# A change to a kernel

A Trainium2 kernel in raw Bass. Each change is traced through the code before it is run; then its result is given, and at the end why.

## The inputs

From the reference program:

~~~python
kernel_name = 'mk_seq_postln_d1_jaxref_r4_eec7fc'
_drawn_inputs = setup_inputs
def setup_inputs(seed: int=0):
    np.random.seed(seed)
    _w = jnp.asarray
    def _L0_attn_setup():
        import jax, jax.numpy as jnp
        import numpy as np
        B, T, C = (2, 512, 256)
        N_HEAD = 16
        HEAD_DIM = C // N_HEAD
        ATTN_MODE = 'local'
        LOCAL_ATTN_CTX = 64
        def build_mask(n, attn_mode, local_attn_ctx):
            i = jnp.arange(n)[:, None]
            j = jnp.arange(n)[None, :]
            causal = j <= i
            if attn_mode == 'all':
                return causal
            if attn_mode == 'local':
                return causal & (j >= i - local_attn_ctx)
            if attn_mode == 'strided':
                return causal & (j % local_attn_ctx == 0)
            raise ValueError(attn_mode)
        key = jax.random.key(seed)
        k1, k2, k3 = jax.random.split(key, 3)
        s = 0.02
        return {'x': jax.random.normal(k1, (B, T, C), dtype=jnp.float32), 'W_attn': jax.random.normal(k2, (C, 3 * C), dtype=jnp.float32) * s, 'b_attn': jnp.zeros((3 * C,), dtype=jnp.float32), 'W_proj': jax.random.normal(k3, (C, C), dtype=jnp.float32) * s, 'b_proj': jnp.zeros((C,), dtype=jnp.float32)}
    _L0_attn_in = _L0_attn_setup()
    def _L0_ffn_setup():
        import jax, jax.numpy as jnp
        import numpy as np
        LN_EPS = 1e-12
        key = jax.random.key(seed)
        ks = jax.random.split(key, 8)
        B, S, H, I, E = (4, 512, 256, 1024, 8)
        sH = 1.0 / np.sqrt(H)
        sI = 1.0 / np.sqrt(I)
        return {'hidden_states': jax.random.normal(ks[0], (B, S, H), dtype=jnp.float32), 'Wr': jax.random.uniform(ks[1], (E, H), jnp.float32, -sH, sH), 'W1': jax.random.uniform(ks[2], (E, H, I), jnp.float32, -sH, sH), 'b1': jax.random.uniform(ks[3], (E, I), jnp.float32, -sH, sH), 'Wo': jax.random.uniform(ks[4], (I, H), jnp.float32, -sI, sI), 'bo': jax.random.uniform(ks[5], (H,), jnp.float32, -sI, sI), 'gamma': jnp.ones((H,), jnp.float32), 'beta': jnp.zeros((H,), jnp.float32)}
    _L0_ffn_in = _L0_ffn_setup()
    _d = {'L0_attn_x': _L0_attn_in['x'], 'L0_attn_W_attn': _L0_attn_in['W_attn'], 'L0_attn_b_attn': _L0_attn_in['b_attn'], 'L0_attn_W_proj': _L0_attn_in['W_proj'], 'L0_attn_b_proj': _L0_attn_in['b_proj'], 'L0_ffn_Wr': _L0_ffn_in['Wr'], 'L0_ffn_W1': _L0_ffn_in['W1'], 'L0_ffn_b1': _L0_ffn_in['b1'], 'L0_ffn_Wo': _L0_ffn_in['Wo'], 'L0_ffn_bo': _L0_ffn_in['bo'], 'L0_ffn_gamma': _L0_ffn_in['gamma'], 'L0_ffn_beta': _L0_ffn_in['beta']}
    _x0 = _d['L0_attn_x']
    _d['L0_attn_x'] = jax.random.normal(jax.random.fold_in(jax.random.key(seed), 1), (2, 2048, 256), dtype=_x0.dtype)
    del _x0
    return _d
def setup_inputs(seed=0):
    import zlib
    import numpy as np
    out = dict(_drawn_inputs(seed))
    spreads = {'L0_attn_b_attn': (0.0, 0.1),
     'L0_attn_b_proj': (0.0, 0.1),
     'L0_ffn_gamma': (1.0, 0.2),
     'L0_ffn_beta': (0.0, 0.1)}
    factors = {'L0_attn_W_attn': 3.177, 'L0_ffn_b1': 8.0, 'L0_ffn_bo': 5.907}
    for name, (base, spread) in spreads.items():
        noise = np.random.default_rng([zlib.crc32(name.encode()), seed]).standard_normal(out[name].shape)
        drawn = base * np.exp(spread * noise) if base else spread * noise
        out[name] = jnp.asarray(drawn.astype(out[name].dtype))
    for name, factor in factors.items():
        out[name] = (out[name] * factor).astype(out[name].dtype)
    return out
~~~

## The kernel

This version passes the check below. Parts that the changes do not touch are left out, as marked.

~~~python
import concourse.bass as bass
from concourse import mybir
from contextlib import ExitStack
def attention_then_routed_ffn(
    nc: bass.Bass,
    x: bass.AP,
    w_attn: bass.AP,
    b_attn: bass.AP,
    w_proj: bass.AP,
    b_proj: bass.AP,
    w_router: bass.AP,
    w1: bass.AP,
    b1: bass.AP,
    w_out: bass.AP,
    b_out: bass.AP,
    gamma: bass.AP,
    beta: bass.AP,
    out: bass.AP,
):
    f32, f16, bf16 = mybir.dt.float32, mybir.dt.float16, mybir.dt.bfloat16
    i32 = mybir.dt.int32
    ALU = mybir.AluOpType
    ACT = mybir.ActivationFunctionType
    AX = mybir.AxisListType
    P = 128
    B, T, C = x.shape
    E, _, I = w1.shape
    N = B * T
    HEADS = 16
    HD = C // HEADS
    BLK = 64
    SCALE = float(HD) ** -0.5
    TILES = N // P
    SEQ = T // P
    CC = C // P
    PAIRS = HEADS // 2
    STRIPS = PAIRS // CC
    UNITS_T = CC * 2
    STACK = 3 * HD
    MROWS = STACK + BLK
    ALIGNED = 96
    LEAD = 4
    VRING = 4
    VW = 3 * HD
    IC = I // P
    SLOT_TILES = TILES + E - 1
    REGION = N + P
    SLOTS = E * REGION + (E - 1) * P
    W_UP = 64.0
    W_DOWN = 1.0 / W_UP
    EPS_OUTER, EPS_FFN = 1e-5, 1e-12
    ONE, MASKED = 32768.0, -65504.0
    SHUT = -1e30
    ROW = C + 1
    NO_TOKEN = 1 << 20
    UNITS = E * CC
    assert UNITS * 2 == TILES and TILES % 2 == 0 and SLOT_TILES % 2 == 1 and LEAD % 2 == 0 and SEQ % 2 == 0
    x_rows = x.rearrange("b (t p) c -> (b t) p c", p=P)
    out_rows = out.rearrange("b t c -> (b t) c")
    w1_units = w1.rearrange("e (k p) i -> (e k) p i", p=P)
    slots = nc.dram_tensor("slots", [SLOTS, ROW], f32, kind="Internal").ap()
    qk_s = nc.dram_tensor("qk_s", [2, C, 3, BLK + N], f16, kind="Internal").ap()
    PARTS = ((0, 0, 1), (0, 1, 0))
    def wait(eng, sem, count):
        if not isinstance(count, int) or count > 0:
            eng.wait_ge(sem, count)
    ctx = ExitStack()
    with ctx:
        def sb(name, shape, dt):
            return ctx.enter_context(nc.sbuf_tensor(name, shape, dt))
        def sem(name):
            return ctx.enter_context(nc.semaphore(name))
# ... lines 73 to 77 left out
        w1s = [sb(f"w1_{s}", [P, UNITS, I], f16) for s in ("hi", "lo")]
        w1_in = sb("w1_in", [P, I], f32)
# ... lines 80 to 93 left out
        ident = sb("ident", [P, P], f32)
        ident_b = sb("ident_b", [P, P], bf16)
        shut = sb("shut", [1, P], bf16)
        zpad = sb("zpad", [P, BLK], f16)
        sel = sb("sel", [P, 2 * UNITS_T, 32], f32)
        spread = sb("spread", [P, UNITS_T, P], f32)
        before = sb("before", [P, P], bf16)
        ones_b = sb("ones_b", [P, P], bf16)
        fill = sb("fill", [P, ROW], f32)
# ... lines 103 to 106 left out
        qk = [[sb(f"qk{k}_{s}", [P, 2, CC, 2 * P], f16) for s in ("hi", "lo")] for k in range(2)]
        qs = [sb(f"qs{k}", [P, HEADS, 2 * P], f16) for k in range(2)]
        ks = [sb(f"ks{k}", [P, 2, HEADS, 2 * P], f16) for k in range(2)]
        v_odd = [sb(f"v_odd{k}", [P, PAIRS, VW], f32) for k in range(VRING)]
        v_even = [sb(f"v_even{k}", [P, PAIRS, VW], f32) for k in range(VRING)]
        mx = [sb(f"mx{k}", [P, P - ALIGNED], bf16) for k in range(2)]
        probs = sb("probs", [P, UNITS_T, STRIPS, 2, BLK], f32)
        stage = probs[:, :, :, :, :].rearrange("p u i e q -> p (u i e q)").bitcast(f16)
        mask_w = stage[0:BLK, 0:2 * P]
        ident_w = stage[0:BLK, 2 * P:4 * P]
        choose = w1s[0][0:2 * PAIRS, UNITS // 2:UNITS // 2 + 4, :].rearrange("p u i -> p (u i)")\
            .rearrange("p (b c i n) -> p b c i n", b=2, c=CC, i=STRIPS)
        rden = sb("rden", [P, BLK], f32)
        rdenT = sb("rdenT", [P, UNITS_T, BLK], f32)
        att = sb("att", [P, UNITS_T, BLK], f32)
# ... lines 122 to 156 left out
        base = sb("base", [1, SLOT_TILES], i32)
# ... lines 158 to 179 left out
        ps = ctx.enter_context(nc.psum_tensor("ps", [P, 8, 512], f32))
        def ps_x(t):
            return ps[:, 0 if t >= LEAD else 4 + t % 2, 0:CC * P].rearrange("p (k t) -> p k t", k=CC)
        def ps_qk(t):
            return ps[:, 6 if t < LEAD and t % 2 else 0, :].rearrange("p (w m t) -> p w m t", w=2, m=CC)
# ... lines 185 to 191 left out
        ps_rden = ps[:, 7, 0:UNITS_T * BLK].rearrange("p (u q) -> p u q", u=UNITS_T)
        ps_lg = ps[:, 7, 0:E]
        ps_rank = ps[:, 7, 0:2 * E]
        ps_mx = ps[0:P - ALIGNED, 2, 0:P // 2].bitcast(bf16)
        ps_h = [ps[:, 2 * k:2 * k + 2, :] for k in range(2)]
        ps_y = [ps[:, 4 + k, 0:C] for k in range(2)]
        ps_sx = [ps[:, 6 + k, 0:CC * P].rearrange("p (k t) -> p k t", k=CC) for k in range(2)]
        qk_w_ld, v_w_ld, attn_w_ld = sem("qk_w_ld"), sem("v_w_ld"), sem("attn_w_ld")
        small_ld, ffn_w_ld = sem("small_ld"), sem("ffn_w_ld")
        xin_ld = [sem(f"xin_ld{k}") for k in range(3)]
        xres_ld = [sem(f"xres_ld{k}") for k in range(2)]
        zpad_st = sem("zpad_st")
        rows_st = [sem(f"rows_st{k}") for k in range(2)]
        qk_st = [sem(f"qk_st{k}") for k in range(2)]
        stack_ld = [sem(f"stack_ld{k}") for k in range(2)]
        vtop_ld = [sem(f"vtop_ld{k}") for k in range(2)]
        vlow_ld = [sem(f"vlow_ld{k}") for k in range(2)]
        w1_ld = [sem(f"w1_ld{k}") for k in range(2)]
        fill_st, pad_st, pad2_st = sem("fill_st"), sem("pad_st"), sem("pad2_st")
        disp_st = [sem(f"disp_st{k}") for k in range(2)]
        consts_done, consts_step, masks_done, zeros_done = sem("consts_done"), sem("consts_step"), sem("masks_done"), sem("zeros_done")
        ident_done, bqk_clear, choose_done = sem("ident_done"), sem("bqk_clear"), sem("choose_done")
        whi_done, wlo_done, bvup_done = sem("whi_done"), sem("wlo_done"), sem("bvup_done")
        setupT_done, setupT_out = sem("setupT_done"), sem("setupT_out")
        xT_done, xh_done, xl_done = sem("xT_done"), sem("xh_done"), sem("xl_done")
        qk_done, qkh_done, qkl_done = sem("qk_done"), sem("qkh_done"), sem("qkl_done")
        v_done, v_out = sem("v_done"), sem("v_out")
        s_done, mx_done, mxT_done, mxT_out = sem("s_done"), sem("mx_done"), sem("mxT_done"), sem("mxT_out")
# ... lines 220 to 226 left out
        w1h_done, w1l_done = sem("w1h_done"), sem("w1l_done")
# ... lines 228 to 241 left out
        xbo_done, xbe_done = sem("xbo_done"), sem("xbe_done")
        out_st = [sem(f"out_st{k}") for k in range(2)]
        QK_LOADS, ATTN_LOADS, SMALL_LOADS, FFN_LOADS = 2, 3, 2, 4
        QK_STORES, STACK_LOADS, ROW_STORES = 6, 3, 4
        N_CONSTS = 1
        def apart(eng):
            eng.wait_ge(attn_w_ld, 16 * ATTN_LOADS)
        def a_tile(t):
            return 0 <= t < TILES
        def upto(t):
            return min(t + 1, TILES)
        FIRST, LAST = -LEAD, TILES + 3
        def unit(step):
            return step % CC, step // CC, 2 * (step % CC) + step // CC
        def turned(it):
            if it < 0:
                return range(min(it + LEAD + (it > FIRST), LEAD), min(it + LEAD + 2, LEAD))
            return range(it + LEAD, min(it + LEAD + 1, TILES))
        WO_AT, WO_PIECES = 8, 4
        def wo_piece(it):
            n = it - WO_AT
            return slice(n * IC // WO_PIECES, (n + 1) * IC // WO_PIECES) if 0 <= n < WO_PIECES else None
        def first_block(t, b):
            return b == 0 and t % SEQ == 0
        def walk_slots(body):
            last = SLOT_TILES - 1
            for j in range(-2, last + 2):
                body(j, j % 2, j // 2, j + 2 <= last, 0 <= j + 1 <= last, 0 <= j <= last, 0 <= j - 1 <= last)
        block = ctx.enter_context(nc.Block())
        @block.sync
        def _(sp):
            sp.dma_start(xin[0][:, :], x_rows[0]).then_inc(xin_ld[0], 16)
# ... lines 274 to 278 left out
            sp.dma_start(wa_in[:, :, 2 * C:3 * C], w_attn_in[:, :, 2 * C:3 * C]).then_inc(v_w_ld, 16)
            sp.dma_start(bv[:, :], b_attn[2 * C:3 * C].unsqueeze(0).broadcast_to([P, C])).then_inc(attn_w_ld, 16)
            sp.dma_start(wp_in, w_proj.rearrange("(k p) n -> p k n", p=P)).then_inc(attn_w_ld, 16)
            sp.dma_start(bp[:, :], b_proj.unsqueeze(0).broadcast_to([P, C])).then_inc(attn_w_ld, 16)
            sp.wait_ge(zeros_done, 1)
            sp.dma_start(qk_s[1, :, :, 0:BLK].rearrange("f j n -> (f j) n").rearrange("(m p) n -> p m n", p=P),
                         zpad[:, :].unsqueeze(1).broadcast_to([P, 3 * C // P, BLK])).then_inc(zpad_st, 16)
            def constant_rows(k):
                sp.dma_start(qs[k][STACK:MROWS, :, :], ident_w.unsqueeze(1).broadcast_to([BLK, HEADS, 2 * P]))\
                    .then_inc(rows_st[k], 16)
                heads = ks[k][:, :, :, :].rearrange("p b h n -> p (b h) n")
                sp.dma_start(heads[STACK:MROWS], mask_w.unsqueeze(1).broadcast_to([BLK, 2 * HEADS, 2 * P]))\
                    .then_inc(rows_st[k], 16)
                for t in range(2):
                    sp.dma_start(heads[MROWS:P, :, t * P:(t + 1) * P],
                                 choose.rearrange("p b c i (e n) -> p (b c i e) n", e=2)).then_inc(rows_st[k], 16)
            sp.wait_ge(masks_done, 1)
            sp.wait_ge(choose_done, 2)
            constant_rows(0)
            def stacks(g):
                k, at = g % 2, BLK + 2 * P * g
                if g == 0:
                    sp.wait_ge(zpad_st, 16)
                sp.wait_ge(qk_st[k], 16 * QK_STORES * (g // 2 + 1))
                wait(sp, st_done, 4 * (2 * g - 2))
                rows = qk_s.rearrange("w (h d) j n -> w (d j) h n", d=HD)
                sp.dma_start(qs[k][0:STACK, :, :], rows[0, :, :, at:at + 2 * P]).then_inc(stack_ld[k], 16)
                for b in range(2):
                    to = at - BLK * (1 - b)
                    sp.dma_start(ks[k][0:STACK, b, :, :], rows[1, :, :, to:to + 2 * P]).then_inc(stack_ld[k], 16)
            for it in range(FIRST, LAST + 1):
                m = it
                if a_tile(m):
# ... lines 312 to 342 left out
                n = it + LEAD
                if n % 2 == 1 and a_tile(n):
                    g = n // 2
                    at = BLK + 2 * P * g
                    for part in range(2):
                        sp.wait_ge(qkl_done if part else qkh_done, n + 1)
                        for w in range(2):
                            for term in range(3):
                                if PARTS[w][term] == part:
                                    sp.dma_start(qk_s[w, :, term, at:at + 2 * P].rearrange("(m p) n -> p m n", p=P),
                                                 qk[g % 2][part][:, w, :, :]).then_inc(qk_st[g % 2], 16)
            sp.wait_ge(pads_known, 1)
            for e in range(E // 2):
                at = sp.value_load(pad_at[0:1, e:e + 1], min_val=0, max_val=SLOTS - P)
                sp.dma_start(slots[bass.ds(at, P), :], fill[:, :]).then_inc(pad_st, 16)
            sp.wait_ge(bases_known, 1)
            def rows_of(j, first, last):
                at = sp.value_load(base[0:1, bass.ds(j, 1)], min_val=0, max_val=SLOTS - P)
                return slots[bass.ds(at, P), first:last]
# ... lines 362 to 371 left out
            def loads(j, p, hf):
                if not isinstance(j, int) or j + 3 < SLOT_TILES:
                    src = rows_of(j + 3, 0, C)
                    sp.wait_ge(sT_done, j + 2)
                    sp.dma_start(xa[1 - p], src).then_inc(xa_ld[1 - p], 16)
                if not isinstance(j, int) or j + 1 < SLOT_TILES:
                    src = rows_of(j + 1, 0, C)
                    wait(sp, xbe_done, j)
                    sp.dma_start(xr[1 - p], src).then_inc(xr_ld[1 - p], 16)
                src = rows_of(j, C - 1, ROW)
                wait(sp, number_out, j - 1)
                sp.dma_start(token[p][:, :], src).then_inc(token_ld[p], 16)
# ... lines 384 to 388 left out
        def _(pool):
            step = [0]
            def link(ins):
                step[0] += 1
                ins.then_inc(consts_step, 1)
                pool.wait_ge(consts_step, step[0])
            nc.gpsimd.memset(ones16[:, :], 1.0)
            link(nc.gpsimd.memset(ident[:, :], 0.0))
            nc.gpsimd.affine_select(out=ident[:, :], in_=ident[:, :], compare_op=ALU.not_equal, fill=1.0,
                                    base=0, pattern=[[-1, P]], channel_multiplier=1).then_inc(ident_done, 1)
            nc.gpsimd.memset(bqk[:, :], 0.0).then_inc(bqk_clear, 1)
            pool.wait_ge(bqk_clear, 1)
            link(nc.gpsimd.memset(mask_w, 0.0))
            for sign, base in ((1, 0), (-1, BLK)):
                link(nc.gpsimd.affine_select(
                    out=mask_w.rearrange("p (t k) -> p t k", k=P), in_=mask_w.rearrange("p (t k) -> p t k", k=P),
                    compare_op=ALU.is_ge, fill=MASKED, base=base, pattern=[[0, 2], [sign, P]], channel_multiplier=-sign))
            link(nc.gpsimd.memset(ident_w, 0.0))
            link(nc.gpsimd.affine_select(
                out=ident_w.rearrange("p (t k) -> p t k", k=BLK), in_=ident_w.rearrange("p (t k) -> p t k", k=BLK),
                compare_op=ALU.not_equal, fill=ONE, base=0, pattern=[[0, 4], [-1, BLK]], channel_multiplier=1))
            nc.gpsimd.memset(zero[:, :], 0.0).then_inc(masks_done, 1)
            pool.wait_ge(masks_done, 1)
            link(nc.gpsimd.tensor_copy(ident_b[:, :], ident[:, :]))
            link(nc.gpsimd.memset(shut[:, :], 0.0))
# ... lines 414 to 454 left out
                           allow_small_or_imprecise_dtypes=True)
            nc.gpsimd.iota(tile_no[:, :, :], pattern=[[1, SLOT_TILES], [0, E]], base=0,
                           channel_multiplier=0, allow_small_or_imprecise_dtypes=True).then_inc(consts_done, 1)
            pool.wait_ge(attn_w_ld, 16 * ATTN_LOADS)
            for it in range(FIRST, LAST + 1):
                n = it - 4
                if a_tile(n):
# ... lines 462 to 531 left out
        def _(act):
# ... lines 533 to 538 left out
            for it in range(FIRST, LAST + 1):
                def exps(step):
                    u = unit(step)[2]
                    if it == step == 0:
                        for k in range(2):
                            act.wait_ge(rows_st[k], 16 * ROW_STORES)
                    act.wait_ge(st_done, 4 * it + step + 1)
                    wait(act, pv_done, 4 * it + step - 3)
                    nc.scalar.activation(probs[:, u, :, :, :], ps_t[step % 2].rearrange("p (i e q) -> p i e q", i=STRIPS, e=2),
                                         ACT.Exp, scale=SCALE).then_inc(exp_done, 1)
                def maxima_rows(b):
                    q = qs[it // 2 % 2][ALIGNED:P, :, it % 2 * P + b * BLK:it % 2 * P + b * BLK + BLK]
                    nc.scalar.activation(q.rearrange("p (h e) n -> p h e n", e=2),
                                         ps_mx.rearrange("p (e n) -> p e n", e=2).unsqueeze(1)
                                         .broadcast_to([P - ALIGNED, PAIRS, 2, BLK]),
                                         ACT.Copy, scale=1.0 / ONE).then_inc(mxT_out, 1)
                new, old, routed = it + LEAD, it - 2, it - 3
                for t in turned(it):
# ... lines 557 to 578 left out
                        .then_inc(whi_done, 1)
                cur = a_tile(it)
                if cur:
                    piece, cols = it // 2, slice(it % 2 * I // 2, (it % 2 + 1) * I // 2)
                    act.wait_ge(w1_ld[it % 2], 16 * (it // 2 + 1))
                    nc.scalar.activation(w1s[0][:, piece, cols], w1_in[:, cols], ACT.Copy, scale=W_UP)\
                        .then_inc(w1h_done, 1)
                    act.wait_ge(mxT_done, it + 1)
                    maxima_rows(0)
                    maxima_rows(1)
# ... lines 589 to 602 left out
                if cur:
                    exps(2)
                    exps(3)
                if a_tile(old):
                    act.wait_ge(x1T_done, old + 1)
                    wait(act, lg_done, old)
                    nc.scalar.activation(x1T[:, :, :], ps_x1, ACT.Copy).then_inc(x1T_out, 1)
            def body3(j, p, hf, load, up, down, norm):
                if load:
# ... lines 612 to 636 left out
            walk_slots(body3)
        @block.vector
        def _(dve):
            nc.vector.memset(zpad[:, :], 0.0).then_inc(zeros_done, 1)
            dve.wait_ge(ident_done, 1)
            for b in range(2):
                rows = ident[0:2 * PAIRS, 0:2 * PAIRS].rearrange("p (c b i) -> p c b i", c=CC, b=2)[:, :, b, :]
                nc.vector.tensor_scalar(choose[:, b, :, :, :], rows.unsqueeze(3).broadcast_to([2 * PAIRS, CC, STRIPS, 2 * P]),
                                        -ONE, None, ALU.mult).then_inc(choose_done, 1)
            dve.wait_ge(whi_done, 1)
            for k in range(CC):
                nc.vector.scalar_tensor_tensor(wa[1][:, k, 0:2 * C], wa_in[:, k, 0:2 * C], W_UP, wa[0][:, k, 0:2 * C],
# ... lines 649 to 652 left out
            for it in range(FIRST, LAST + 1):
                def maxima(step):
                    if not a_tile(it):
                        return
                    u = unit(step)[2]
                    dve.wait_ge(s_done, 4 * it + step + 1)
                    wait(dve, mxT_done, it - 1)
                    at = MROWS - ALIGNED + STRIPS * u
                    nc.vector.tensor_reduce(mx[it % 2][:, at:at + STRIPS],
                                            ps_s[step % 2].rearrange("p (i k) -> p i k", k=P), AX.X, ALU.max)\
                        .then_inc(mx_done, 1)
# ... lines 664 to 716 left out
                    wait(dve, rank_done, routed)
                    nc.vector.tensor_scalar(onehot[:, :], desc[:, :], first[:, :], None, ALU.is_equal)\
                        .then_inc(onehot_done, 1)
                if a_tile(it):
                    piece, cols = it // 2, slice(it % 2 * I // 2, (it % 2 + 1) * I // 2)
                    dve.wait_ge(w1h_done, it + 1)
                    nc.vector.scalar_tensor_tensor(w1s[1][:, piece, cols], w1_in[:, cols], W_UP,
                                                   w1s[0][:, piece, cols], ALU.mult, ALU.subtract)\
                        .then_inc(w1l_done, 1)
# ... lines 726 to 751 left out
                    wait(dve, disp_st[routed % 2], 16 * (routed // 2))
                    nc.vector.tensor_copy(slot_of[routed % 2][:, :], slot_f[:, :]).then_inc(slot_done, 1)
                if it == FIRST + 1:
                    dve.wait_ge(whi_done, 3)
                    for k in range(CC):
                        last = nc.vector.scalar_tensor_tensor(wa[1][:, k, 2 * C:3 * C], wa_in[:, k, 2 * C:3 * C], W_UP,
                                                              wa[0][:, k, 2 * C:3 * C], ALU.mult, ALU.subtract)
# ... lines 759 to 768 left out
            def link(ins):
                step[0] += 1
                ins.then_inc(table_step, 1)
                dve.wait_ge(table_step, step[0])
# ... lines 773 to 791 left out
                def split(j, buf, half):
                    a, b = half * IC // 2, (half + 1) * IC // 2
                    dve.wait_ge(hh_done, 2 * j + 1 + half)
                    wait(dve, ffn_done, j - 1)
                    nc.vector.tensor_tensor(h[buf][1][:, a:b, :], g[buf][:, a:b, :], h[buf][0][:, a:b, :],
                                            ALU.subtract).then_inc(hl_done, 1)
# ... lines 798 to 847 left out
        def _(pe):
            mm = nc.tensor.matmul
            def product(dst, left, right, start=True, stop=True):
                terms = [(l, r) for k in range(len(left)) for l, r in
                         ((left[k][0], right[k][0]), (left[k][1], right[k][0]), (left[k][0], right[k][1]))]
                for n, (l, r) in enumerate(terms):
                    last = mm(dst, l, r, start=start and n == 0, stop=stop and n == len(terms) - 1)
                return last
            def queries(t, c, i, e, b):
                return qs[t // 2 % 2][:, 2 * (STRIPS * c + i) + e, t % 2 * P + b * BLK:t % 2 * P + b * BLK + BLK]
            def keys(t, c, i, e, b):
                return ks[t // 2 % 2][:, b, 2 * (STRIPS * c + i) + e, t % 2 * P:t % 2 * P + P]
            pe.wait_ge(ident_done, 1)
            for it in range(FIRST, LAST + 1):
                def scores(step):
                    if not a_tile(it):
                        return
                    c, b, u = unit(step)
                    if step == 0:
                        pe.wait_ge(stack_ld[it // 2 % 2], 16 * STACK_LOADS * (it // 4 + 1))
                        wait(pe, mxT_out, 2 * it)
                    if it in (0, 2) and step == 0:
                        pe.wait_ge(rows_st[it // 2], 16 * ROW_STORES)
                    wait(pe, mx_done, 4 * it + step - 1)
                    first = first_block(it, b)
                    if first:
                        mm(ps_s[step % 2].rearrange("p (i k) -> p i k", i=STRIPS), ones_b[0:1, :],
                           shut[:, :].unsqueeze(1).broadcast_to([1, STRIPS, P]),
                           start=True, stop=False, skip_group_check=True)
                    for i in range(STRIPS):
                        for e in range(2):
                            last = mm(ps_s[step % 2][BLK * e:BLK * e + BLK, i * P:(i + 1) * P],
                                      queries(it, c, i, e, b)[0:MROWS], keys(it, c, i, e, b)[0:MROWS],
                                      start=i == 0 and not first, stop=i == STRIPS - 1,
                                      tile_position=(0, BLK * e), skip_group_check=True)
                    last.then_inc(s_done, 1)
# ... lines 884 to 964 left out
                            [(wa[0][:, k, 2 * C:3 * C], wa[1][:, k, 2 * C:3 * C]) for k in range(CC)]).then_inc(v_done, 1)
                if a_tile(it):
                    pe.wait_ge(mx_done, 4 * it + 4)
                    nc.tensor.transpose(ps_mx, mx[it % 2][:, :], ident_b[:, :]).then_inc(mxT_done, 1)
                if a_tile(done):
                    pe.wait_ge(rden_done, done + 1)
                    wait(pe, lg_out, routed + 1)
                    for u in range(UNITS_T):
# ... lines 973 to 1012 left out
            TURNS = 17
# ... lines 1014 to 1023 left out
                def weights(s, k, ic):
                    return w1s[s][:, bass.ds(e * CC + k, 1), ic * P:(ic + 1) * P].rearrange("p a i -> p (a i)")
                if down:
                    wait(pe, y2_done, j - 1)
                def output(first, last):
                    for n in range(first, last):
                        ic, (hs, ws) = n // 3, ((0, 0), (1, 0), (0, 1))[n % 3]
                        if n in (0, 3 * IC // 2):
                            pe.wait_ge(hl_done, 2 * j + 1 + (n > 0))
                        ins = mm(ps_y[p], h[p][hs][:, ic, :], wo[ws][:, ic, :], start=n == 0, stop=n == 3 * IC - 1)
                        if n == 3 * IC - 1:
                            ins.then_inc(ffn_done, 1)
# ... lines 1036 to 1055 left out
_INS = ['L0_attn_x', 'L0_attn_W_attn', 'L0_attn_b_attn', 'L0_attn_W_proj', 'L0_attn_b_proj', 'L0_ffn_Wr',
        'L0_ffn_W1', 'L0_ffn_b1', 'L0_ffn_Wo', 'L0_ffn_bo', 'L0_ffn_gamma', 'L0_ffn_beta']
_OUTS = [((2, 2048, 256), 'float32')]
def kernel(**inputs):
# ... lines 1060 to 1065 left out
    for name in _INS:
        a = _np.ascontiguousarray(inputs[name])
        arrays[f"in_{name}_dram"] = a
        args.append(nc.dram_tensor(f"in_{name}_dram", a.shape, _mybir.dt.from_np(a.dtype), kind="ExternalInput").ap())
    for i, (shape, dtype) in enumerate(_OUTS):
        dt = _mybir.dt.from_np(_np.dtype(dtype))
        args.append(nc.dram_tensor(f"out_{i}_dram", shape, dt, kind="ExternalOutput").ap())
# ... lines 1073 to 1077 left out
~~~

## The check

Each version is built for the chip and then run in the instruction-level simulator with its race detector on. The run must end, and the outputs must be finite and agree with the reference within bounds. A version can fail by a data race, a semaphore race, a deadlock, NaN or inf, wrong values, a read of memory that it has not written, or a refusal by the build. The simulator fills memory that was never written with NaN and refuses most reads of bytes that still belong to an earlier tile.

## Change 1, to the kernel above

~~~diff
--- before.py
+++ after.py
@@ -59,7 +59,7 @@
     out_rows = out.rearrange("b t c -> (b t) c")
     w1_units = w1.rearrange("e (k p) i -> (e k) p i", p=P)
     slots = nc.dram_tensor("slots", [SLOTS, ROW], f32, kind="Internal").ap()
-    qk_s = nc.dram_tensor("qk_s", [2, C, 3, BLK + N], f16, kind="Internal").ap()
+    qk_s = nc.dram_tensor("qk_s", [2, TILES // 2, P, 3, CC, 2 * P], f16, kind="Internal").ap()
     PARTS = ((0, 0, 1), (0, 1, 0))
     def wait(eng, sem, count):
         if not isinstance(count, int) or count > 0:
@@ -94,7 +94,6 @@
         ident = sb("ident", [P, P], f32)
         ident_b = sb("ident_b", [P, P], bf16)
         shut = sb("shut", [1, P], bf16)
-        zpad = sb("zpad", [P, BLK], f16)
         sel = sb("sel", [P, 2 * UNITS_T, 32], f32)
         spread = sb("spread", [P, UNITS_T, P], f32)
         before = sb("before", [P, P], bf16)
@@ -112,10 +111,9 @@
         mx = [sb(f"mx{k}", [P, P - ALIGNED], bf16) for k in range(2)]
         probs = sb("probs", [P, UNITS_T, STRIPS, 2, BLK], f32)
         stage = probs[:, :, :, :, :].rearrange("p u i e q -> p (u i e q)").bitcast(f16)
-        mask_w = stage[0:BLK, 0:2 * P]
+        mask_w = stage[:, 0:2 * P]
         ident_w = stage[0:BLK, 2 * P:4 * P]
-        choose = w1s[0][0:2 * PAIRS, UNITS // 2:UNITS // 2 + 4, :].rearrange("p u i -> p (u i)")\
-            .rearrange("p (b c i n) -> p b c i n", b=2, c=CC, i=STRIPS)
+        choose = stage[:, 4 * P:4 * P + 2 * PAIRS].rearrange("p (b i c) -> p b i c", b=2, c=CC)
         rden = sb("rden", [P, BLK], f32)
         rdenT = sb("rdenT", [P, UNITS_T, BLK], f32)
         att = sb("att", [P, UNITS_T, BLK], f32)
@@ -192,7 +190,7 @@
         ps_rden = ps[:, 7, 0:UNITS_T * BLK].rearrange("p (u q) -> p u q", u=UNITS_T)
         ps_lg = ps[:, 7, 0:E]
         ps_rank = ps[:, 7, 0:2 * E]
-        ps_mx = ps[0:P - ALIGNED, 2, 0:P // 2].bitcast(bf16)
+        ps_mx = ps[0:P - ALIGNED, 2, 0:P].bitcast(bf16).rearrange("p (e m n) -> p e m n", e=2, m=CC)
         ps_h = [ps[:, 2 * k:2 * k + 2, :] for k in range(2)]
         ps_y = [ps[:, 4 + k, 0:C] for k in range(2)]
         ps_sx = [ps[:, 6 + k, 0:CC * P].rearrange("p (k t) -> p k t", k=CC) for k in range(2)]
@@ -200,7 +198,6 @@
         small_ld, ffn_w_ld = sem("small_ld"), sem("ffn_w_ld")
         xin_ld = [sem(f"xin_ld{k}") for k in range(3)]
         xres_ld = [sem(f"xres_ld{k}") for k in range(2)]
-        zpad_st = sem("zpad_st")
         rows_st = [sem(f"rows_st{k}") for k in range(2)]
         qk_st = [sem(f"qk_st{k}") for k in range(2)]
         stack_ld = [sem(f"stack_ld{k}") for k in range(2)]
@@ -210,7 +207,8 @@
         fill_st, pad_st, pad2_st = sem("fill_st"), sem("pad_st"), sem("pad2_st")
         disp_st = [sem(f"disp_st{k}") for k in range(2)]
         consts_done, consts_step, masks_done, zeros_done = sem("consts_done"), sem("consts_step"), sem("masks_done"), sem("zeros_done")
-        ident_done, bqk_clear, choose_done = sem("ident_done"), sem("bqk_clear"), sem("choose_done")
+        ident_done, bqk_clear = sem("ident_done"), sem("bqk_clear")
+        window_done = [sem(f"window_done{k}") for k in range(2)]
         whi_done, wlo_done, bvup_done = sem("whi_done"), sem("wlo_done"), sem("bvup_done")
         setupT_done, setupT_out = sem("setupT_done"), sem("setupT_out")
         xT_done, xh_done, xl_done = sem("xT_done"), sem("xh_done"), sem("xl_done")
@@ -242,7 +240,7 @@
         xbo_done, xbe_done = sem("xbo_done"), sem("xbe_done")
         out_st = [sem(f"out_st{k}") for k in range(2)]
         QK_LOADS, ATTN_LOADS, SMALL_LOADS, FFN_LOADS = 2, 3, 2, 4
-        QK_STORES, STACK_LOADS, ROW_STORES = 6, 3, 4
+        QK_STORES, ROW_STORES = 6, 2
         N_CONSTS = 1
         def apart(eng):
             eng.wait_ge(attn_w_ld, 16 * ATTN_LOADS)
@@ -253,6 +251,8 @@
         FIRST, LAST = -LEAD, TILES + 3
         def unit(step):
             return step % CC, step // CC, 2 * (step % CC) + step // CC
+        def stack_loads(g):
+            return sum(4 + 2 * (n > 0) for n in range(g % 2, g + 1, 2))
         def turned(it):
             if it < 0:
                 return range(min(it + LEAD + (it > FIRST), LEAD), min(it + LEAD + 2, LEAD))
@@ -267,6 +267,12 @@
             last = SLOT_TILES - 1
             for j in range(-2, last + 2):
                 body(j, j % 2, j // 2, j + 2 <= last, 0 <= j + 1 <= last, 0 <= j <= last, 0 <= j - 1 <= last)
+        def window_rows(eng, k, b, c):
+            r = slice(ALIGNED, P)
+            return eng.tensor_tensor(
+                ks[k][r, b, :, :].rearrange("r (i e m) n -> r i e m n", e=2, m=CC)[:, :, :, c, :],
+                mask_w[r, :].unsqueeze(1).unsqueeze(1).broadcast_to([P - ALIGNED, STRIPS, 2, 2 * P]),
+                choose[r, b, :, c].unsqueeze(2).unsqueeze(3).broadcast_to([P - ALIGNED, STRIPS, 2, 2 * P]), ALU.add)
         block = ctx.enter_context(nc.Block())
         @block.sync
         def _(sp):
@@ -280,32 +286,31 @@
             sp.dma_start(bv[:, :], b_attn[2 * C:3 * C].unsqueeze(0).broadcast_to([P, C])).then_inc(attn_w_ld, 16)
             sp.dma_start(wp_in, w_proj.rearrange("(k p) n -> p k n", p=P)).then_inc(attn_w_ld, 16)
             sp.dma_start(bp[:, :], b_proj.unsqueeze(0).broadcast_to([P, C])).then_inc(attn_w_ld, 16)
-            sp.wait_ge(zeros_done, 1)
-            sp.dma_start(qk_s[1, :, :, 0:BLK].rearrange("f j n -> (f j) n").rearrange("(m p) n -> p m n", p=P),
-                         zpad[:, :].unsqueeze(1).broadcast_to([P, 3 * C // P, BLK])).then_inc(zpad_st, 16)
             def constant_rows(k):
                 sp.dma_start(qs[k][STACK:MROWS, :, :], ident_w.unsqueeze(1).broadcast_to([BLK, HEADS, 2 * P]))\
                     .then_inc(rows_st[k], 16)
-                heads = ks[k][:, :, :, :].rearrange("p b h n -> p (b h) n")
-                sp.dma_start(heads[STACK:MROWS], mask_w.unsqueeze(1).broadcast_to([BLK, 2 * HEADS, 2 * P]))\
+                sp.dma_start(ks[k][STACK:ALIGNED, :, :, :].rearrange("p b h n -> p (b h) n"),
+                             mask_w[STACK:ALIGNED, :].unsqueeze(1).broadcast_to([ALIGNED - STACK, 2 * HEADS, 2 * P]))\
                     .then_inc(rows_st[k], 16)
-                for t in range(2):
-                    sp.dma_start(heads[MROWS:P, :, t * P:(t + 1) * P],
-                                 choose.rearrange("p b c i (e n) -> p (b c i e) n", e=2)).then_inc(rows_st[k], 16)
             sp.wait_ge(masks_done, 1)
-            sp.wait_ge(choose_done, 2)
             constant_rows(0)
             def stacks(g):
-                k, at = g % 2, BLK + 2 * P * g
-                if g == 0:
-                    sp.wait_ge(zpad_st, 16)
+                k = g % 2
                 sp.wait_ge(qk_st[k], 16 * QK_STORES * (g // 2 + 1))
                 wait(sp, st_done, 4 * (2 * g - 2))
-                rows = qk_s.rearrange("w (h d) j n -> w (d j) h n", d=HD)
-                sp.dma_start(qs[k][0:STACK, :, :], rows[0, :, :, at:at + 2 * P]).then_inc(stack_ld[k], 16)
-                for b in range(2):
-                    to = at - BLK * (1 - b)
-                    sp.dma_start(ks[k][0:STACK, b, :, :], rows[1, :, :, to:to + 2 * P]).then_inc(stack_ld[k], 16)
+                if g == 0:
+                    sp.wait_ge(zeros_done, 1)
+                q, new = (qk_s[w, g].rearrange("(h d) j m n -> (d j) h m n", d=HD) for w in range(2))
+                sp.dma_start(qs[k][0:STACK, :, :].rearrange("r (h m) n -> r h (m n)", m=CC),
+                             q.rearrange("r h m n -> r h (m n)")).then_inc(stack_ld[k], 16)
+                sp.dma_start(ks[k][0:STACK, 1, :, :].rearrange("r (h m) n -> r h (m n)", m=CC),
+                             new.rearrange("r h m n -> r h (m n)")).then_inc(stack_ld[k], 16)
+                windows = ks[k][0:STACK, 0, :, :].rearrange("r (h m) n -> r h m n", m=CC)
+                for m in range(CC):
+                    sp.dma_start(windows[:, :, m, BLK:2 * P], new[:, :, m, 0:2 * P - BLK]).then_inc(stack_ld[k], 16)
+                    if g > 0:
+                        prev = qk_s[1, g - 1].rearrange("(h d) j m n -> (d j) h m n", d=HD)
+                        sp.dma_start(windows[:, :, m, 0:BLK], prev[:, :, m, 2 * P - BLK:2 * P]).then_inc(stack_ld[k], 16)
             for it in range(FIRST, LAST + 1):
                 m = it
                 if a_tile(m):
@@ -343,14 +348,14 @@
                 n = it + LEAD
                 if n % 2 == 1 and a_tile(n):
                     g = n // 2
-                    at = BLK + 2 * P * g
                     for part in range(2):
                         sp.wait_ge(qkl_done if part else qkh_done, n + 1)
                         for w in range(2):
                             for term in range(3):
                                 if PARTS[w][term] == part:
-                                    sp.dma_start(qk_s[w, :, term, at:at + 2 * P].rearrange("(m p) n -> p m n", p=P),
-                                                 qk[g % 2][part][:, w, :, :]).then_inc(qk_st[g % 2], 16)
+                                    sp.dma_start(qk_s[w, g, :, term, :, :].rearrange("p m n -> p (m n)"),
+                                                 qk[g % 2][part][:, w, :, :].rearrange("p m n -> p (m n)"))\
+                                        .then_inc(qk_st[g % 2], 16)
             sp.wait_ge(pads_known, 1)
             for e in range(E // 2):
                 at = sp.value_load(pad_at[0:1, e:e + 1], min_val=0, max_val=SLOTS - P)
@@ -399,7 +404,7 @@
             nc.gpsimd.memset(bqk[:, :], 0.0).then_inc(bqk_clear, 1)
             pool.wait_ge(bqk_clear, 1)
             link(nc.gpsimd.memset(mask_w, 0.0))
-            for sign, base in ((1, 0), (-1, BLK)):
+            for sign, base in ((1, STACK), (-1, BLK - STACK)):
                 link(nc.gpsimd.affine_select(
                     out=mask_w.rearrange("p (t k) -> p t k", k=P), in_=mask_w.rearrange("p (t k) -> p t k", k=P),
                     compare_op=ALU.is_ge, fill=MASKED, base=base, pattern=[[0, 2], [sign, P]], channel_multiplier=-sign))
@@ -407,6 +412,13 @@
             link(nc.gpsimd.affine_select(
                 out=ident_w.rearrange("p (t k) -> p t k", k=BLK), in_=ident_w.rearrange("p (t k) -> p t k", k=BLK),
                 compare_op=ALU.not_equal, fill=ONE, base=0, pattern=[[0, 4], [-1, BLK]], channel_multiplier=1))
+            link(nc.gpsimd.memset(choose, 0.0))
+            for b in range(2):
+                link(nc.gpsimd.affine_select(
+                    out=choose[:, b, :, :], in_=choose[:, b, :, :], compare_op=ALU.not_equal, fill=-ONE,
+                    base=-MROWS - STRIPS * b, pattern=[[-1, STRIPS], [-2 * STRIPS, CC]], channel_multiplier=1))
+            link(nc.gpsimd.affine_select(out=mask_w, in_=mask_w, compare_op=ALU.is_ge, fill=0.0,
+                                         base=MROWS - 1, pattern=[[0, 2 * P]], channel_multiplier=-1))
             nc.gpsimd.memset(zero[:, :], 0.0).then_inc(masks_done, 1)
             pool.wait_ge(masks_done, 1)
             link(nc.gpsimd.tensor_copy(ident_b[:, :], ident[:, :]))
@@ -455,6 +467,12 @@
                            allow_small_or_imprecise_dtypes=True)
             nc.gpsimd.iota(tile_no[:, :, :], pattern=[[1, SLOT_TILES], [0, E]], base=0,
                            channel_multiplier=0, allow_small_or_imprecise_dtypes=True).then_inc(consts_done, 1)
+            pool.wait_ge(consts_done, N_CONSTS)
+            for b in range(2):
+                for c in range(CC):
+                    last = window_rows(nc.gpsimd, 1, b, c)
+            last.then_inc(window_done[1], 1)
+            pool.wait_ge(window_done[1], 1)
             pool.wait_ge(attn_w_ld, 16 * ATTN_LOADS)
             for it in range(FIRST, LAST + 1):
                 n = it - 4
@@ -542,15 +560,16 @@
                     if it == step == 0:
                         for k in range(2):
                             act.wait_ge(rows_st[k], 16 * ROW_STORES)
+                            act.wait_ge(window_done[k], 1)
                     act.wait_ge(st_done, 4 * it + step + 1)
                     wait(act, pv_done, 4 * it + step - 3)
                     nc.scalar.activation(probs[:, u, :, :, :], ps_t[step % 2].rearrange("p (i e q) -> p i e q", i=STRIPS, e=2),
                                          ACT.Exp, scale=SCALE).then_inc(exp_done, 1)
                 def maxima_rows(b):
                     q = qs[it // 2 % 2][ALIGNED:P, :, it % 2 * P + b * BLK:it % 2 * P + b * BLK + BLK]
-                    nc.scalar.activation(q.rearrange("p (h e) n -> p h e n", e=2),
-                                         ps_mx.rearrange("p (e n) -> p e n", e=2).unsqueeze(1)
-                                         .broadcast_to([P - ALIGNED, PAIRS, 2, BLK]),
+                    nc.scalar.activation(q.rearrange("p (i h) n -> p i h n", i=STRIPS),
+                                         ps_mx.rearrange("p e m n -> p (e m) n").unsqueeze(1)
+                                         .broadcast_to([P - ALIGNED, STRIPS, 2 * CC, BLK]),
                                          ACT.Copy, scale=1.0 / ONE).then_inc(mxT_out, 1)
                 new, old, routed = it + LEAD, it - 2, it - 3
                 for t in turned(it):
@@ -579,10 +598,6 @@
                         .then_inc(whi_done, 1)
                 cur = a_tile(it)
                 if cur:
-                    piece, cols = it // 2, slice(it % 2 * I // 2, (it % 2 + 1) * I // 2)
-                    act.wait_ge(w1_ld[it % 2], 16 * (it // 2 + 1))
-                    nc.scalar.activation(w1s[0][:, piece, cols], w1_in[:, cols], ACT.Copy, scale=W_UP)\
-                        .then_inc(w1h_done, 1)
                     act.wait_ge(mxT_done, it + 1)
                     maxima_rows(0)
                     maxima_rows(1)
@@ -603,6 +618,10 @@
                 if cur:
                     exps(2)
                     exps(3)
+                    piece, cols = it // 2, slice(it % 2 * I // 2, (it % 2 + 1) * I // 2)
+                    act.wait_ge(w1_ld[it % 2], 16 * (it // 2 + 1))
+                    nc.scalar.activation(w1s[0][:, piece, cols], w1_in[:, cols], ACT.Copy, scale=W_UP)\
+                        .then_inc(w1h_done, 1)
                 if a_tile(old):
                     act.wait_ge(x1T_done, old + 1)
                     wait(act, lg_done, old)
@@ -637,12 +656,10 @@
             walk_slots(body3)
         @block.vector
         def _(dve):
-            nc.vector.memset(zpad[:, :], 0.0).then_inc(zeros_done, 1)
-            dve.wait_ge(ident_done, 1)
-            for b in range(2):
-                rows = ident[0:2 * PAIRS, 0:2 * PAIRS].rearrange("p (c b i) -> p c b i", c=CC, b=2)[:, :, b, :]
-                nc.vector.tensor_scalar(choose[:, b, :, :, :], rows.unsqueeze(3).broadcast_to([2 * PAIRS, CC, STRIPS, 2 * P]),
-                                        -ONE, None, ALU.mult).then_inc(choose_done, 1)
+            nc.vector.memset(ks[0][0:STACK, 0, :, 0:BLK], 0.0).then_inc(zeros_done, 1)
+            dve.wait_ge(masks_done, 1)
+            for c in range(CC):
+                window_rows(nc.vector, 0, 0, c)
             dve.wait_ge(whi_done, 1)
             for k in range(CC):
                 nc.vector.scalar_tensor_tensor(wa[1][:, k, 0:2 * C], wa_in[:, k, 0:2 * C], W_UP, wa[0][:, k, 0:2 * C],
@@ -717,9 +734,9 @@
                     wait(dve, rank_done, routed)
                     nc.vector.tensor_scalar(onehot[:, :], desc[:, :], first[:, :], None, ALU.is_equal)\
                         .then_inc(onehot_done, 1)
-                if a_tile(it):
-                    piece, cols = it // 2, slice(it % 2 * I // 2, (it % 2 + 1) * I // 2)
-                    dve.wait_ge(w1h_done, it + 1)
+                if a_tile(done):
+                    piece, cols = done // 2, slice(done % 2 * I // 2, (done % 2 + 1) * I // 2)
+                    dve.wait_ge(w1h_done, done + 1)
                     nc.vector.scalar_tensor_tensor(w1s[1][:, piece, cols], w1_in[:, cols], W_UP,
                                                    w1s[0][:, piece, cols], ALU.mult, ALU.subtract)\
                         .then_inc(w1l_done, 1)
@@ -752,6 +769,9 @@
                     wait(dve, disp_st[routed % 2], 16 * (routed // 2))
                     nc.vector.tensor_copy(slot_of[routed % 2][:, :], slot_f[:, :]).then_inc(slot_done, 1)
                 if it == FIRST + 1:
+                    for c in range(CC):
+                        last = window_rows(nc.vector, 0, 1, c)
+                    last.then_inc(window_done[0], 1)
                     dve.wait_ge(whi_done, 3)
                     for k in range(CC):
                         last = nc.vector.scalar_tensor_tensor(wa[1][:, k, 2 * C:3 * C], wa_in[:, k, 2 * C:3 * C], W_UP,
@@ -854,9 +874,9 @@
                     last = mm(dst, l, r, start=start and n == 0, stop=stop and n == len(terms) - 1)
                 return last
             def queries(t, c, i, e, b):
-                return qs[t // 2 % 2][:, 2 * (STRIPS * c + i) + e, t % 2 * P + b * BLK:t % 2 * P + b * BLK + BLK]
+                return qs[t // 2 % 2][:, CC * (2 * i + e) + c, t % 2 * P + b * BLK:t % 2 * P + b * BLK + BLK]
             def keys(t, c, i, e, b):
-                return ks[t // 2 % 2][:, b, 2 * (STRIPS * c + i) + e, t % 2 * P:t % 2 * P + P]
+                return ks[t // 2 % 2][:, b, CC * (2 * i + e) + c, t % 2 * P:t % 2 * P + P]
             pe.wait_ge(ident_done, 1)
             for it in range(FIRST, LAST + 1):
                 def scores(step):
@@ -864,10 +884,11 @@
                         return
                     c, b, u = unit(step)
                     if step == 0:
-                        pe.wait_ge(stack_ld[it // 2 % 2], 16 * STACK_LOADS * (it // 4 + 1))
+                        pe.wait_ge(stack_ld[it // 2 % 2], 16 * stack_loads(it // 2))
                         wait(pe, mxT_out, 2 * it)
                     if it in (0, 2) and step == 0:
                         pe.wait_ge(rows_st[it // 2], 16 * ROW_STORES)
+                        pe.wait_ge(window_done[it // 2], 1)
                     wait(pe, mx_done, 4 * it + step - 1)
                     first = first_block(it, b)
                     if first:
@@ -965,7 +986,9 @@
                             [(wa[0][:, k, 2 * C:3 * C], wa[1][:, k, 2 * C:3 * C]) for k in range(CC)]).then_inc(v_done, 1)
                 if a_tile(it):
                     pe.wait_ge(mx_done, 4 * it + 4)
-                    nc.tensor.transpose(ps_mx, mx[it % 2][:, :], ident_b[:, :]).then_inc(mxT_done, 1)
+                    for m in range(CC):
+                        last = nc.tensor.transpose(ps_mx[:, :, m, :], mx[it % 2][:, :], ident_b[:, :])
+                    last.then_inc(mxT_done, 1)
                 if a_tile(done):
                     pe.wait_ge(rden_done, done + 1)
                     wait(pe, lg_out, routed + 1)
~~~

### Trace

1. Hunks in order.
 - `qk_s` becomes `[2, 16, 128, 3, 2, 256]`.
 - `zpad`, `zpad_st` and `choose_done` go; `window_done[2]` comes.
 - `mask_w` covers 128 partitions. `choose` moves from `w1s[0]` to `stage` columns 512:528.
 - `ps_mx` doubles to 128 fp32 columns of bank 2.
 - `ROW_STORES` drops from 4 to 2. `STACK_LOADS` becomes `stack_loads(g)`.
 - `window_rows` is new, called on Vector for `ks[0]` and on GpSimd for `ks[1]`.
 - SP: the pad store goes; `constant_rows`, `stacks` and the q/k stores are rewritten.
 - Pool: new selects for mask and `choose`, then four `window_rows`.
 - ACT: `exps` waits for `window_done`, `maxima_rows` is reshaped, and the w1 high part moves after `exps(3)`.
 - DVE: memset of `ks[0]`, window rows, and the w1 low part indexed by `done`.
 - PE: head index `CC*(2i+e)+c`, new waits, two transposes.

2. Head order. A store puts feature m·128+p at `qk_s[w, g, p, term, m, :]`. With p = (h d), the true head is 8m+h. The load writes index 2h+m. `keys` reads 2(2i+e)+c, so h = 2i+e and m = c, which is true head 8c+2i+e. The old index was 2(4c+i)+e, the same number. Rows are (d j) on both sides: strides 1536 and 512 merge, since 3·512 = 1536. Both sides of the q load are [48, 8, 512].

3. Window columns. For b=0, columns 64:256 receive keys 0:192 of the group, and 0:64 receive keys 192:256 of group g-1. The odd tile reads columns 128:256, which are keys 64:192; that is 64 before its start through its first 64. For b=1 the load is the whole group. At g=8 the previous keys belong to the other sequence, but `first_block(16, 0)` is true and the shut matmul is issued, as it was for the old layout.

4. Is the first half-window at g=0 ever unwritten? `nc.vector.memset(ks[0][0:STACK, 0, :, 0:BLK], 0.0).then_inc(zeros_done, 1)` writes it. SP waits `zeros_done` inside `stacks(0)` before issuing its loads, and PE waits for those loads. The chain orders the memset before the matmul. Group 2 overwrites these bytes only after `st_done` reaches 8, the end of tiles 0 and 1.

5. Counts. `stacks(0)` issues q, new and two windows: 4. Later groups issue 6. `stack_loads`: g=0 gives 4, g=1 gives 6, g=2 gives 10, g=15 gives 48 (eight odd groups of 6). These agree. A later load into the same buffer waits for `st_done`, which lies beyond PE's wait for the earlier one, so no two groups share a partial count. The previous group's DRAM rows: `stacks(g-1)` already waited on the other `qk_st` on SP. Stores stay at six per group. `constant_rows` now issues two DMAs, matching `ROW_STORES` = 2.

6. Mask values. Row p corresponds to r = p-48. The first select keeps 48-p+k >= 0, so k >= r. The second keeps 16+p-k >= 0, so k <= r+64. Both equal the old conditions. The final select keeps 111-p >= 0 and zeroes rows 112..127. `choose` receives -ONE where p = 112+4b+i+8c. `maxima` writes column 16+4u+i with u = 2c+b, which after the shift by 96 is row 112+8c+4b+i. They match, and rows below 112 of `choose` are zero from its memset.

7. `window_rows`. The output is [32, 4, 2, 256] with head 4i+2e+c. The mask operand has steps (0, 0, 1) and the choose operand (2, 0, 0): three free dims each. All start at partition 96, so the Vector hazard for inputs in different quadrants, described in the Trainium skill's VectorE page, does not arise. Rows 96..111 get mask+0, rows 112..127 get 0+choose. Both values fit f16. DMA rows 48:96 and this write do not overlap.

8. Are `mask_w` and `choose` ready? On Pool each select is linked by `consts_step`, and `masks_done` comes from a later memset. Vector waits `masks_done`. Pool has passed all links before its own calls, then waits `consts_done` once, and its count is 1.

9. Can `probs` be overwritten while `stage` is still read? `exps` at it=0, step 0 waits both `rows_st` and both `window_done`. `window_done[0]` is on the last Vector call at it=-3; the two b=0 calls precede it on the same strict-FIFO engine. `window_done[1]` is on the fourth Pool call; each core runs its share in order and completion needs all eight, so it covers the first three. PE waits `window_done[it // 2]` at it=0 and 2, before its first read of each buffer. Neither producer sits behind the it=0 work of PE or ACT in the printed lines.

10. `ps_mx` growth: 256 bf16 in 512 bytes of bank 2. Lines 185–191 are left out, so its neighbours are not shown. The printed guards suit an overlap with a score buffer: the transpose waits `mx_done` 4·it+4, and the next tile's scores wait `mxT_out` 2·it. Under those guards a wider window is as ordered as the old one. If another tenant in those left-out lines sat in columns 64:128 it would be unseen.

11. The two transposes write runs of 64 bf16 starting at byte 0 or 128 of each 256-byte e half. The Trainium skill's PSUM page says 2-byte transposes write aligned pairs; even runs on 4-byte boundaries land correctly. Each clears the bits of the bank but not the data, so the second does not spoil the first. Increment on `last` covers both, since PE completes in order. `maxima_rows` reads (e m) = 4 groups repeated over i, landing in head 4i+2e+m, with the e value for both m. This is right. Whether the builder takes a [32, 2, 64] output for a 2-D transpose is not shown; element counts agree at 128 columns, and nothing printed refuses it.

12. w1 move. ACT converts tile it after `exps(3)`; DVE takes `done`, whose definition in this block is left out (PE uses the same name). If it is it-1, DVE waits on ACT's previous trip, and the last piece, 31, comes at it=32, inside LAST=35. The refill of `w1_in` by SP is in left-out lines 312–342. A wait for the piece two tiles back would still be met one trip earlier. No cycle follows from printed lines. The old `choose` no longer occupies `w1s[0]`, so that write has no reader to race.

13. Removed waits: `ident_done` on DVE is implied by the later `masks_done` on Pool. The `choose_done` and `zpad_st` waits lose their buffers. The semaphore total is unchanged (two out, two in), and SBUF shrinks.

14. Weighing: no certain fault is found. Riskiest is the wider `ps_mx`, closed by `wait(pe, mxT_out, 2 * it)` and `pe.wait_ge(mx_done, 4 * it + 4)`, with the 3-D transpose output and the unseen w1 refill next. The forecast is a pass, with some doubt left to those lines.

Verdict before the run: it passes the check (chance of passing: 77 in 100).

### Result

The version passed the check. It also gave the right result on a Trainium2 chip.

## Why change 1 passed

A near version failed with a data race:

~~~text
RaceCondition: Serialization hazard (Pool instruction with Q7 core 6 writing SBUF partitions 96-111 then Pool instruction with Q7 core 0 writing SBUF partitions 96-111): the earlier instruction is Pool instruction #55 and engine Pool is only synchronized with Pool instructions through #45 when the current instruction issues; two Q7 cores both reading, or both writing, the same 16 SBUF partitions at the same time can corrupt data and hang the Pool engine (seen on trn2 hardware). Make the Pool engine wait for the earlier instruction's completion before it issues the current one.
Earlier instruction:
[cut]
~~~

From that version to this one:

~~~diff
--- before.py
+++ after.py
@@ -468,8 +468,10 @@
             nc.gpsimd.iota(tile_no[:, :, :], pattern=[[1, SLOT_TILES], [0, E]], base=0,
                            channel_multiplier=0, allow_small_or_imprecise_dtypes=True).then_inc(consts_done, 1)
+            pool.wait_ge(consts_done, N_CONSTS)
             for b in range(2):
                 for c in range(CC):
                     last = window_rows(nc.gpsimd, 1, b, c)
             last.then_inc(window_done[1], 1)
+            pool.wait_ge(window_done[1], 1)
             pool.wait_ge(attn_w_ld, 16 * ATTN_LOADS)
             for it in range(FIRST, LAST + 1):
~~~

The place most likely to break was Pool's new `window_rows(nc.gpsimd, 1, b, c)`. Its output starts at partition 96 and spans 32 partitions, so, counting Q7 cores from the operand's start partition, core 0 writes 96-111. An instruction starting at partition 0 writes 96-111 with core 6. The message states the rule: two Q7 cores must not both read, or both write, the same 16 SBUF partitions at once, and Pool must wait for the earlier instruction's completion. The Trainium skill's GPSIMD page agrees that consecutive Pool instructions are no barrier between cores.

`pool.wait_ge(consts_done, N_CONSTS)` orders the window calls after the iota carrying `consts_done`. The near version lacked it, and its message describes exactly this pair of cores, with Pool synchronized only through #45 when the earlier instruction was #55. Which instruction #55 is, the cut message does not name; likely it is one of the constant-building instructions ahead of the window calls.

`pool.wait_ge(window_done[1], 1)` guards the other side, window calls before later Pool work in the tile loop. The near version stopped at the first side, so a run lacking only this second wait is not run.

The trace in hindsight. Step 9 came nearest: it used the Q7 cores' independence, but only for `window_done[1]` covering earlier calls. Step 8 noted that Pool "then waits `consts_done` once, and its count is 1" and treated it as readiness of `mask_w` and `choose`, missing the hazard between cores that the wait closes. `window_done[1]` as a wait on Pool itself was never examined.

Step 14, with "Riskiest is the wider `ps_mx`", leaves the Pool window calls out of its list of risks, and they are where the near version failed.

Steps 10, 11 and 12 rested on left-out lines or unseen builder behaviour; the pass settles the `ps_mx` neighbours, the transpose output and the `w1_in` refill for this version.

To carry over. When a change adds Pool instructions whose operands start at a different partition from their neighbours on that engine, check that Pool waits for completion on both sides, since the Q7 cores then map to different partitions.
